# A change to a kernel

A Trainium2 kernel in raw Bass. Each change is traced through the code before it is run; then its result is given, and at the end why.

## The inputs

From the reference program:

~~~python
kernel_name = 'mk_adaln_d1_jaxref_r4_e501ff'
_drawn_inputs = setup_inputs
def setup_inputs(seed: int=0):
    np.random.seed(seed)
    _w = jnp.asarray
    def _L0_attn_setup():
        import jax, jax.numpy as jnp
        import numpy as np
        N_HEAD = 16
        key = jax.random.key(seed)
        k1, k2, k3 = jax.random.split(key, 3)
        B, T, C = (4, 512, 512)
        x = jax.random.normal(k1, (B, T, C), dtype=jnp.float32)
        W_attn = jax.random.normal(k2, (3 * C, C), dtype=jnp.float32) * 0.02
        W_proj = jax.random.normal(k3, (C, C), dtype=jnp.float32) * 0.02
        return {'x': x, 'W_attn': W_attn, 'W_proj': W_proj}
    _L0_attn_in = _L0_attn_setup()
    def _L0_ffn_setup():
        import jax, jax.numpy as jnp
        import numpy as np
        B, P = (32, 64)
        DIMS = [512, 1024, 1024, 512]
        key = jax.random.key(seed)
        ks = jax.random.split(key, 7)
        def lin(k, fan_out, fan_in):
            s = 1.0 / np.sqrt(fan_in)
            return jax.random.uniform(k, (fan_out, fan_in), jnp.float32, -s, s)
        return {'classifier_input': jax.random.normal(ks[0], (B, P, DIMS[0]), jnp.float32), 'W1': lin(ks[1], DIMS[1], DIMS[0]), 'b1': jax.random.uniform(ks[2], (DIMS[1],), jnp.float32, -0.02, 0.02), 'W2': lin(ks[3], DIMS[2], DIMS[1]), 'b2': jax.random.uniform(ks[4], (DIMS[2],), jnp.float32, -0.02, 0.02), 'W3': lin(ks[5], DIMS[3], DIMS[2]), 'b3': jax.random.uniform(ks[6], (DIMS[3],), jnp.float32, -0.02, 0.02)}
    _L0_ffn_in = _L0_ffn_setup()
    _L0_c = _w((lambda *s: np.random.randn(*s).astype(np.float32) * 0.05)(8, 512))
    _L0_wmod = _w((lambda *s: np.random.randn(*s).astype(np.float32) * 0.05)(512, 6 * 512) * 512 ** (-0.5))
    _d = {'L0_attn_x': _L0_attn_in['x'], 'L0_attn_W_attn': _L0_attn_in['W_attn'], 'L0_attn_W_proj': _L0_attn_in['W_proj'], 'L0_ffn_W1': _L0_ffn_in['W1'], 'L0_ffn_b1': _L0_ffn_in['b1'], 'L0_ffn_W2': _L0_ffn_in['W2'], 'L0_ffn_b2': _L0_ffn_in['b2'], 'L0_ffn_W3': _L0_ffn_in['W3'], 'L0_ffn_b3': _L0_ffn_in['b3'], 'L0_c': _L0_c, 'L0_wmod': _L0_wmod}
    _x0 = _d['L0_attn_x']
    _d['L0_attn_x'] = jax.random.normal(jax.random.fold_in(jax.random.key(seed), 1), (8, 512, 512), dtype=_x0.dtype)
    del _x0
    return _d
def setup_inputs(seed=0):
    import zlib
    import numpy as np
    out = dict(_drawn_inputs(seed))
    spreads = {}
    factors = {'L0_attn_W_attn': 8.0,
     'L0_attn_W_proj': 8.0,
     'L0_ffn_W1': 10.56,
     'L0_ffn_b1': 64.0,
     'L0_ffn_b2': 64.0,
     'L0_ffn_b3': 63.723,
     'L0_ffn_W2': 2.973}
    for name, (base, spread) in spreads.items():
        noise = np.random.default_rng([zlib.crc32(name.encode()), seed]).standard_normal(out[name].shape)
        drawn = base * np.exp(spread * noise) if base else spread * noise
        out[name] = jnp.asarray(drawn.astype(out[name].dtype))
    for name, factor in factors.items():
        out[name] = (out[name] * factor).astype(out[name].dtype)
    return out
~~~

## The kernel

This version passes the check below. Parts that the changes do not touch are left out, as marked.

~~~python
from contextlib import ExitStack
import concourse.bass as bass
from concourse import mybir
F32 = mybir.dt.float32
F32R = mybir.dt.float32r
F16 = mybir.dt.float16
BF16 = mybir.dt.bfloat16
ALU = mybir.AluOpType
ACT = mybir.ActivationFunctionType
AX = mybir.AxisListType
P = 128
B, T, C = 8, 512, 512
# ... lines 13 to 16 left out
NT = T // P
# ... lines 18 to 25 left out
VW = 3 * D + 1
# ... lines 27 to 32 left out
class Memory:
    def __init__(self, nc, ctx):
        self.nc, self.ctx = nc, ctx
    def sb(self, name, shape, dt=F32):
        return self.ctx.enter_context(self.nc.sbuf_tensor(name, shape, dt))
    def banks(self, name, n):
        return [self.ctx.enter_context(self.nc.psum_tensor(f"{name}{i}", [P, 512], F32)) for i in range(n)]
    def sem(self, name):
        return self.ctx.enter_context(self.nc.semaphore(name))
# ... lines 42 to 57 left out
BY_QUERY = ((0, 0, 3, 0), (1, 0, 2, 0), (1, 0, 0, 384), (2, 1, 3, 0), (3, 1, 2, 0), (3, 1, 0, 384),
            (4, 0, 1, 0), (4, 1, 1, 256))
BY_KEY = ((0, 0, 0, 0), (1, 0, 3, 0), (1, 0, 1, 128), (2, 1, 0, 0), (3, 1, 3, 0), (3, 1, 1, 128),
# ... lines 61 to 63 left out
def diagonals(bank, u, by_key):
    first = {t: col if by_key else col + P * t for u2, _, t, col in (BY_KEY if by_key else BY_QUERY) if u2 == u}
# ... lines 66 to 103 left out
def attention(nc, mem, x, wqkv_t, c_t, wmod, ident, mod_cols, attn_dram, gate_dram):
# ... lines 105 to 147 left out
    aggr_done, var_ready, rstd_ready, x_norm, mod_ready = (
        mem.sem(n) for n in ("aggr_done", "var_ready", "rstd_ready", "x_norm", "mod_ready"))
# ... lines 150 to 166 left out
    def w_block(tile, k):
        return tile[:, :, W_ORDER[k]:W_ORDER[k] + W_BLOCK]
# ... lines 169 to 172 left out
        column, half = MOD_LOADS[i]
# ... lines 174 to 207 left out
    with nc.Block() as block:
        @block.sync
        def _(sp):
# ... lines 211 to 237 left out
            def slot(b, p, first, more):
# ... lines 239 to 241 left out
                for u in range(UNITS):
# ... lines 243 to 247 left out
                    done = behind(b, p, 4, first)
# ... lines 249 to 259 left out
        def _(pool):
# ... lines 261 to 309 left out
            def slot(b, p, first, more):
                for u in range(UNITS):
                    key = behind(b, p, 2, first)
# ... lines 313 to 316 left out
                    done = behind(b, p, 4, first)
                    if u == 0 and done:
# ... lines 319 to 323 left out
                        nc.gpsimd.tensor_tensor(
                            o[:, g % 2, :, q % 2 * 2 * D:(q % 2 + 1) * 2 * D].rearrange("p t (h d) -> p t h d", h=2),
                            o_sum[:, q % 2], o_rcp[:, q % 2].to_broadcast([P, NT, 2, D]), ALU.mult)\
# ... lines 327 to 333 left out
        def _(act):
# ... lines 335 to 360 left out
            def after_item(n, item, very_first=False):
# ... lines 362 to 370 left out
                elif item[0] == QK:
# ... lines 372 to 374 left out
            def weights_high(k):
                act.wait_ge(raw_in[k], 16)
                nc.scalar.copy(w_block(wqkv[:, 0], k), w_block(raw, k)).then_inc(w_hi, 1)
# ... lines 378 to 386 left out
            def slot(b, p, first, more):
                if first and p == 2:
                    act.wait_ge(gates_out, 16)
                for u in range(UNITS):
                    key = behind(b, p, 2, first)
# ... lines 392 to 405 left out
                    turned = behind(b, p, 1, first)
# ... lines 407 to 416 left out
        def _(dve):
# ... lines 418 to 434 left out
            def normalise(n, tiles):
                dve.wait_ge(rstd_ready, n + 1)
                for t in tiles:
                    nc.vector.tensor_scalar(xt[:, t, :], xt[:, t, :], mean_var[:, t, 0:1], rstd[:, t:t + 1],
                                            ALU.subtract, ALU.mult).then_inc(x_norm, 1)
# ... lines 440 to 467 left out
            def weights_low(k):
                dve.wait_ge(w_hi, k + 1)
                nc.vector.tensor_tensor(w_block(wqkv[:, 1], k), w_block(raw, k), f32(w_block(wqkv[:, 0], k)),
# ... lines 471 to 510 left out
            def gather_output(n, q, hh):
# ... lines 512 to 514 left out
                parts = o_bank[:, 0:NT * VW].rearrange("p (t w) -> p t w", t=NT)
                nc.vector.tensor_reduce(o_sum[:, q % 2, :, hh, :],
                                        parts[:, :, 0:3 * D].rearrange("p t (k d) -> p t d k", k=3),
                                        axis=AX.X, op=ALU.add)
                nc.vector.reciprocal(o_rcp[:, q % 2, :, hh, :], parts[:, :, 3 * D:VW]).then_inc(o_taken, 1)
            def slot(b, p, first, more):
                for u in range(UNITS):
                    if first and p == 1 and u in (0, 2):
                        take_gate(u // 2)
                    turned = behind(b, p, 1, first)
# ... lines 525 to 534 left out
                    weighted = behind(b, p, 3, first)
                    if weighted and u in (2, 4):
                        gather_output(*weighted, u // 2 - 1)
                    if p < PAIRS:
                        bank = score_bank[(UNITS * p + u) % 2]
                        dve.wait_ge(score_done, unit_no(b, p, u) + 1)
                        if u == 4:
                            last = nc.vector.reduce_max(row_max[:, p % 2, :, 1],
                                                        bank[:].rearrange("p (h k) -> p h k", h=2), AX.X)
                        else:
                            for _, hh, t, col in (r for r in BY_QUERY if r[0] == u):
                                last = nc.vector.reduce_max(row_max[:, p % 2, hh, t:t + 1],
                                                            bank[:, col:col + P * (t + 1)], AX.X)
                        last.then_inc(score_taken, 1)
                    key = behind(b, p, 2, first)
# ... lines 550 to 564 left out
        def _(pe):
            def turn(n, c):
                if c == 0:
                    pe.wait_ge(x_norm, NT * (n + 1))
# ... lines 569 to 592 left out
            def do_item(n, item):
# ... lines 594 to 598 left out
                elif item[0] == QK:
# ... lines 600 to 679 left out
            def slot(b, p, first, more):
                if first and p == 2:
                    pe.wait_ge(gate_step, GATE_STEPS)
                    pe.wait_ge(ones_ready, 1 + GROUPS)
                if first and p == 3:
                    pe.wait_ge(mod_taken, 2 * MOD_STEPS)
                for u in range(UNITS):
                    if first and p == 0 and u in (2, 4):
                        gate_rows(u // 2 - 1)
                    key = behind(b, p, 2, first)
# ... lines 690 to 694 left out
                    turned = behind(b, p, 1, first)
# ... lines 696 to 704 left out
                    weighted = behind(b, p, 3, first)
# ... lines 706 to 709 left out
EXPAND, MIDDLE, CONTRACT = range(3)
CHUNKS = 3 * B
STEPS = 7
# ... lines 713 to 716 left out
C11, C12, C21, C22 = range(4)
RAW_OPS = {0: 0, 3: 2, 6: 3}
TEMP_OPS = {4: 0, 5: 1}
MADE_OPS = {0: C11, 3: C21, 5: C22}
SUM_OPS = (2, 4, 1, 6)
X2_AT = {B + 1: (0, 1), B + 2: (2,), B + 3: (3,), B + 4: (4,), B + 5: (5,), B + 6: (6, 7)}
def layer(n):
    return n // B
def op_no(n, s):
    return STEPS * n + s
def sum_no(n, i):
    return 4 * n + i
def done_no(n, s, bank):
    if layer(n) < CONTRACT:
        return 2 * op_no(n, s) + bank
    return 2 * STEPS * CONTRACT * B + op_no(n - CONTRACT * B, s)
U2, U3, Y22, Y21, Y12 = range(5)
def post_no(n, what, bank):
    if layer(n) < CONTRACT:
        return 10 * n + 2 * what + bank
    return 10 * CONTRACT * B + 5 * (n - CONTRACT * B) + what
def p1_no(n, bank):
    return 2 * n + bank if layer(n) < CONTRACT else 2 * CONTRACT * B + n - CONTRACT * B
RELU_ORDER = (C11, C22, C21, C12)
# ... lines 741 to 747 left out
def aux_at(k, s, m):
    return [(kind, k + ahead, i) for kind, ahead, i in AUX_AT.get((s, m), []) if k + ahead < B]
AUX_FIRST = [(kind, 0, i) for kind in (TURNED, PROJ, ROWS) for i in range(4)] \
    + [(TURNED, 1, i) for i in range(4)] + [(PROJ, 1, 0), (PROJ, 1, 1)]
# ... lines 752 to 758 stand in the diff
    with ExitStack() as whole_ctx:
        whole = Memory(mem.nc, whole_ctx).sb(f"{name}_whole", shape)
    return whole, mem.sb(name, shape, F32R)
def mlp(nc, mem, x, attn_dram, gate_dram, y_dram, y2_dram, x2_dram, wproj_t, w1_t, w2_t, w3_t, b1_c, b2_c, b3, ident, mod_cols,
# ... lines 763 to 776 left out
    with ExitStack() as first_ctx:
        first_op = twins(Memory(nc, first_ctx), "late_op0", [P, 2, 4, HB])
    blk = [mem.sb(f"blk{i}", [P, 4, HB]) for i in range(2)]
    with ExitStack() as h2_ctx:
        h2 = Memory(nc, h2_ctx).sb("h2", [P, NC_, T])
    with ExitStack() as sixth_ctx:
        sixth_op = twins(Memory(nc, sixth_ctx), "late_op5", [P, 2, 4, HB])
    blk += [mem.sb(f"blk{i}", [P, 4, HB]) for i in range(2, 4)]
    ring_whole, ring = zip(*(twins(mem, f"op{i}", [P, 2, 4, HB]) for i in range(3)))
    with ExitStack() as seventh_ctx:
        seventh_op = twins(Memory(nc, seventh_ctx), "late_op6", [P, 2, 4, HB])
    temp = [mem.sb(f"op_sum{i}", [P, 4, HB]) for i in range(2)]
    with ExitStack() as expand_ctx:
        emem = Memory(nc, expand_ctx)
# ... lines 791 to 795 left out
        w1_whole, w1 = zip(*(twins(emem, f"w1_{s}", [P, 2, 2, 512]) for s in range(STEPS)))
        ga = emem.sb("gate_attn", [P, 2, C])
        gated = emem.sb("gated", [P, 2, C])
    with ExitStack() as middle_ctx:
        mmem = Memory(nc, middle_ctx)
# ... lines 801 to 809 stand in the diff
        w3_pairs = {s: twins(cmem, f"w3_{s}", [P, 2, 4, HB]) for s in (0, 6, 1, 3, 2, 4)}
        x2t = cmem.sb("x2_tiles", [P, 2, NT, C])
# ... lines 812 to 820 left out
    const_in, gb_in = mem.sem("const_in"), mem.sem("gb_in")
    at_in, proj_in = mem.sem("at_in"), mem.sem("proj_in")
    w1_in = [mem.sem(f"w1_in{i}") for i in range(4)]
    w2_in = [mem.sem(f"w2_in{i}") for i in range(5)]
# ... lines 825 to 830 left out
    y2_out = [mem.sem(f"y2_out{i}") for i in range(STEPS)]
    late_in = [mem.sem(f"late_in{i}") for i in range(STEPS)]
# ... lines 833 to 836 left out
    (w_sum, w_hi, w_ready, att_hi, att_lo, proj_taken, x2_ready, aggr_done, var_ready, rstd_ready, x_norm, rows_act,
     gb_b3_ready, xs_ready, minus_mean, aux_done, op_hi, op_ready, op_sum, prod_done, p1_done, post_done, relu_done, g_done,
     add_done, y_sum, consts) = (mem.sem(n) for n in (
         "w_sum", "mlp_w_hi", "w_ready", "att_hi", "att_lo", "proj_taken", "x2_ready", "mlp_aggr_done",
# ... lines 841 to 843 left out
    def op(n, s):
        if layer(n) == CONTRACT:
            return late[s]
        return ring[op_no(n, s) % 3][:, :, 0:K_TILES[layer(n)], :]
    def op_whole(n, s):
        if layer(n) == CONTRACT:
# ... lines 850 to 861 left out
    def ring_wait(engine, n, s):
        if op_no(n, s) >= 3:
            before = divmod(op_no(n, s) - 3, STEPS)
# ... lines 865 to 867 left out
    def bank_of(n, s, half):
        return acc[SUMS[s]][half if layer(n) < CONTRACT else n % 2]
    def halves(n):
        return range(BANKS[layer(n)])
    def part(tile, n, half):
        return tile[:, half if layer(n) < CONTRACT else n % 2, :]
# ... lines 874 to 879 left out
    def w_block(src, k_half, m_half, k_tiles, width):
        return src.rearrange("(c p) n -> p c n", p=P)[:, k_tiles * k_half:k_tiles * (k_half + 1),
                                                      width * m_half:width * (m_half + 1)]
    with nc.Block() as whole:
        @whole.sync
        def _(sp):
# ... lines 886 to 889 left out
            def load_x(k):
                if k >= 2:
                    sp.wait_ge(x2_out[k % 2], 16 * (k // 2))
                    sp.wait_ge(x_norm, NT * (k - 1))
                sp.dma_start(xt[:, k % 2], rows_of(x, k)).then_inc(x_in[k % 2], 16)
            def load_ga(k):
                if k >= 2:
                    sp.wait_ge(proj_taken, NT * (k - 1))
                sp.dma_start(ga[:, k % 2], gate_dram[k:k + 1, 0:C].to_broadcast([P, C])).then_inc(ga_in[k % 2], 16)
            def load_x2_rows(k):
                if k:
                    sp.wait_ge(xs_out, 16 * k)
                sp.wait_ge(x2_out[k % 2], 16 * (k // 2 + 1))
                sp.dma_start(x2[:], rows_of(x2_dram, k)).then_inc(xs_in, 16)
                if k:
                    sp.wait_ge(gb_b3_ready, k)
                sp.dma_start(gb_row[:], gate_dram[k:k + 1, C:2 * C].to_broadcast([P, C])).then_inc(gb_in, 16)
            def store_x2_rows(k):
                sp.wait_ge(xs_ready, k + 1)
                sp.dma_start(rows_of(x2_dram, k), x2[:]).then_inc(xs_out, 16)
            def load_block(n, i):
# ... lines 911 to 917 left out
                elif i >= 2:
# ... lines 919 to 932 left out
            def load_late(n, s):
                k = n - CONTRACT * B
                if k:
                    sp.wait_ge(prod_done, done_no(n - 1, s, 0) + 1)
                elif s in (0, 5):
                    sp.wait_ge(op_sum, sum_no(n - 1, 3) + 1)
                    sp.wait_ge(op_ready, op_no(n - 1, {0: 0, 5: 6}[s]) + 1)
                elif s == 6:
# ... lines 941 to 953 left out
            sp.dma_start(c11[:], w_block(w1_t, 0, 0, 2, 512)).then_inc(w1_in[0], 16)
            sp.dma_start(u3[:], w_block(w1_t, 0, 1, 2, 512)).then_inc(w1_in[1], 16)
            sp.dma_start(w1_whole[5][:, 1], w_block(w1_t, 1, 1, 2, 512)).then_inc(w1_in[2], 16)
            sp.dma_start(w1_whole[3][:, 1], w_block(w1_t, 1, 0, 2, 512)).then_inc(w1_in[3], 16)
# ... lines 958 to 964 left out
            def expand(n):
# ... lines 966 to 971 left out
                    load_ga(k + 2)
                if n:
# ... lines 974 to 980 stand in the diff
                    load_at(k + 3)
# ... lines 982 to 987 stand in the diff
                    load_block(B, 3)
                    load_block(B, 2)
                if k + 1 < B:
                    store_x2(k + 1)
                store_block(n, C11)
                store_block(n, C22)
                store_block(n, C21)
            def middle(n):
                last = n == CONTRACT * B - 1
# ... lines 997 to 1003 stand in the diff
                else:
                    sp.wait_ge(op_sum, sum_no(n, 3) + 1)
                    sp.wait_ge(op_ready, op_no(n, 0) + 1)
                    sp.dma_start(w3_raw, w_block(w3_t, 0, 1, 4, HB)).then_inc(w3_in[1], 16)
                    sp.wait_ge(prod_done, done_no(n, 0, 1) + 1)
# ... lines 1009 to 1028 stand in the diff
                    load_gate(0)
                    load_gate(1)
                    load_late(n + 1, 6)
# ... lines 1032 to 1037 left out
                for k in extra[1:]:
                    store_x2_rows(k)
                store_made(n, 5)
# ... lines 1041 to 1046 stand in the diff
            def load_gate(k):
                if k >= 2:
                    sp.wait_ge(g_done, 4 * (k - 1))
                sp.dma_start(gb[:, k % 2], gate_dram[k:k + 1, C:2 * C].to_broadcast([P, C])).then_inc(gate_in[k % 2], 16)
# ... lines 1051 to 1060 left out
            def contract(n):
                k = n - CONTRACT * B
# ... lines 1063 to 1093 left out
            for i in range(STEPS):
# ... lines 1095 to 1103 left out
        def _(act):
# ... lines 1105 to 1108 left out
            def normalise(k):
# ... lines 1110 to 1113 left out
                for t in range(NT):
                    nc.scalar.activation(xn[:, t, :], xt[:, k % 2, t, :], ACT.Identity, scale=rstd[:, t:t + 1],
                                         bias=shift[:, t:t + 1]).then_inc(x_norm, 1)
# ... lines 1117 to 1125 left out
            def hi(n, s):
                dst = op(n, s)[:, 0]
                if layer(n) == CONTRACT:
                    act.wait_ge(late_in[s], 16 * (n - CONTRACT * B + 1))
                    nc.scalar.copy(dst, op_whole(n, s)).then_inc(op_hi, 1)
                elif s in RAW_OPS:
                    i = RAW_OPS[s]
                    block_wait(act, n, i)
                    ring_wait(act, n, s)
                    nc.scalar.copy(dst, block(n, i)).then_inc(op_hi, 1)
                elif s in TEMP_OPS:
                    i = TEMP_OPS[s]
                    act.wait_ge(op_sum, sum_no(n, (0, 2)[i]) + 1)
                    ring_wait(act, n, s)
                    nc.scalar.copy(dst, temp_view(n, i)).then_inc(op_hi, 1)
                else:
                    act.wait_ge(op_sum, sum_no(n, (1, 3)[s - 1]) + 1)
                    nc.scalar.copy(dst, op_whole(n, s)).then_inc(op_hi, 1)
            def first_product(n):
                for half in halves(n):
                    act.wait_ge(prod_done, done_no(n, 0, half) + 1)
                    if n >= CONTRACT * B + 2:
                        act.wait_ge(add_done, 4 * (n - 2 - CONTRACT * B) + RELU_ORDER.index(C22) + 1)
                    elif half == 0 and n > B:
                        act.wait_ge(y2_out[5], 16 * min(n - B, B))
                        act.wait_ge(y_sum, 4 * min(n - B, B) - 2)
                    elif half == 0 and n:
                        act.wait_ge(y_out[C22], 16 * n)
                    nc.scalar.copy(part(p1, n, half), bank_of(n, 0, half)[:]).then_inc(p1_done, 1)
            def relu(n, i):
                bias = (b1_cols, b2_cols)[layer(n)]
                for m in range(4):
                    here = made[i][:, m // 2, m % 2 * HB:m % 2 * HB + HB]
                    src = here
                    if i == C11:
                        if m % 2 == 0:
                            act.wait_ge(prod_done, done_no(n, 3, m // 2) + 1)
                        if m == 0 and n > B:
                            act.wait_ge(y2_out[0], 16 * (n - B))
                            act.wait_ge(y_sum, 4 * (n - B) - 1)
                        elif m == 0 and n:
                            act.wait_ge(y_out[C11], 16 * n)
                        src = acc["a"][m // 2][:, m % 2 * HB:m % 2 * HB + HB]
                    elif m % 2 == 0:
                        act.wait_ge(post_done, post_no(n, {C22: Y22, C21: Y21, C12: Y12}[i], m // 2) + 1)
                    f = 4 * BLOCKS[i][0] + m
                    nc.scalar.activation(here, src, ACT.Relu, bias=bias[:, f:f + 1]).then_inc(relu_done, 1)
# ... lines 1173 to 1177 left out
            def w1_hi(s):
# ... lines 1179 to 1181 left out
                else:
                    act.wait_ge(w_sum, SUMS_W1)
                    act.wait_ge(w1_in[3], 16)
                    nc.scalar.copy(w1[s][:, 0], w1_whole[s][:, 1]).then_inc(w_hi, 1)
            def w2_hi(s):
                for half in range(2):
                    c = slice(2 * half, 2 * half + 2)
# ... lines 1189 to 1195 stand in the diff
                        act.wait_ge(w2_in[4], 16)
                    elif s == 6:
                        act.wait_ge(prod_done, done_no(B - 1, 5, 1) + 1)
# ... lines 1199 to 1205 stand in the diff
                nc.scalar.copy(w3[s][:, 0], w3_whole[s][:, 1]).then_inc(w_hi, 1)
            for half in range(2):
                proj_hi(half)
# ... lines 1209 to 1214 left out
            hi(0, 0)
            for c in range(NC_):
                turned_hi(1, c)
            for s in range(1, STEPS):
                w1_hi(s)
            hi(0, 1)
            act.wait_ge(const_in, 32)
            def expand(n):
                k = n
                last = k == B - 1
                hi(n, 2)
                if n:
                    relu(n - 1, C12)
# ... lines 1228 to 1233 stand in the diff
                hi(n, 5)
                for c in (2, 3):
                    if k + 2 < B:
                        turned_hi(k + 2, c)
                if k + 1 < B:
                    normalise(k + 1)
                relu(n, C11)
                hi(n, 6)
# ... lines 1242 to 1274 stand in the diff
                if n == CONTRACT * B - 1:
                    for s in range(3):
                        w3_hi(s)
                relu(n, C22)
                hi(n + 1, 0)
                if n == CONTRACT * B - 1:
                    for s in range(3, STEPS):
                        w3_hi(s)
                relu(n, C21)
                hi(n + 1, 1)
            def contract(n):
# ... lines 1286 to 1293 stand in the diff
                    hi(n + 1, 1)
            for k in range(B):
# ... lines 1296 to 1301 left out
        def _(dve):
# ... lines 1303 to 1328 left out
            def minus_means(k):
                dve.wait_ge(rstd_ready, k + 1)
                if k:
                    dve.wait_ge(x_norm, NT * k)
                nc.vector.scalar_tensor_tensor(out=shift[:], in0=mean_var[:, :, 0], scalar=-1.0, in1=rstd[:],
                                               op0=ALU.mult, op1=ALU.mult).then_inc(minus_mean, 1)
            def first_op_sum(n):
                block_wait(dve, n, 1)
                block_wait(dve, n, 0)
# ... lines 1338 to 1348 stand in the diff
                dve.wait_ge(op_sum, sum_no(n, 1) + 1)
                nc.vector.tensor_tensor(temp_view(n, 1), op_whole(n, 1), block(n, 2), ALU.subtract).then_inc(op_sum, 1)
            def third_op_sum(n):
                ring_wait(dve, n, 2)
                nc.vector.tensor_tensor(op_whole(n, 2), block(n, 3), block(n, 1), ALU.subtract).then_inc(op_sum, 1)
            def late_sums(n, which):
                k = n - B
                if which == 0:
                    dve.wait_ge(relu_done, relu_no(n, C12, 3) + 1)
                    if k:
                        dve.wait_ge(y2_out[2], 16 * k)
                    nc.vector.tensor_tensor(s3[:], c11[:], u2[:], ALU.subtract).then_inc(y_sum, 1)
                    dve.wait_ge(y_sum, 4 * k + 1)
                    nc.vector.tensor_tensor(u2[:], u2[:], p1[:], ALU.add).then_inc(y_sum, 1)
                else:
                    dve.wait_ge(y_sum, 4 * k + 2)
                    if k:
                        dve.wait_ge(y2_out[1], 16 * k)
                    nc.vector.tensor_tensor(s2[:], u2[:], c11[:], ALU.subtract).then_inc(y_sum, 1)
                    dve.wait_ge(y_sum, 4 * k + 3)
                    if k:
                        dve.wait_ge(y2_out[6], 16 * k)
                    nc.vector.tensor_tensor(s4[:], u3[:], s2[:], ALU.subtract).then_inc(y_sum, 1)
            def add_bias_rows(k):
                dve.wait_ge(gb_in, 16 * (k + 2))
                if k:
                    dve.wait_ge(xs_ready, k)
                nc.vector.tensor_tensor(gb_b3[:], gb_row[:], b3_rows[:], ALU.mult).then_inc(gb_b3_ready, 1)
                dve.wait_ge(xs_in, 16 * (k + 1))
                dve.wait_ge(gb_b3_ready, k + 1)
                nc.vector.tensor_tensor(x2[:], x2[:], gb_b3[:].unsqueeze(1).broadcast_to([P, NT, C]), ALU.add)\
                    .then_inc(xs_ready, 1)
            def lo(n, s):
                whole_value = op_whole(n, s)
                if layer(n) < CONTRACT:
                    if s in RAW_OPS:
                        whole_value = block(n, RAW_OPS[s])
                    elif s in TEMP_OPS:
                        whole_value = temp_view(n, TEMP_OPS[s])
                dve.wait_ge(op_hi, op_no(n, s) + 1)
                nc.vector.tensor_tensor(op(n, s)[:, 1], whole_value, f32(op(n, s)[:, 0]), ALU.subtract)\
                    .then_inc(op_ready, 1)
            def buffer_free(n, i):
                if n >= CONTRACT * B + 2:
                    dve.wait_ge(add_done, 4 * (n - 2 - CONTRACT * B) + RELU_ORDER.index(i) + 1)
                elif n > B:
                    chunks = min(n - B, B)
                    if i == C12:
                        dve.wait_ge(y2_out[4], 16 * chunks)
                        dve.wait_ge(y_sum, 4 * chunks - 1)
                    else:
                        dve.wait_ge(y2_out[{C21: 3, C11: 0}[i]], 16 * chunks)
                        dve.wait_ge(y_sum, 4 * chunks)
                elif n:
                    dve.wait_ge(y_out[i], 16 * n)
            def second_sum(n):
                for half in halves(n):
                    dve.wait_ge(prod_done, done_no(n, 1, half) + 1)
                    dve.wait_ge(p1_done, p1_no(n, half) + 1)
                    if half == 0:
                        buffer_free(n, C12)
                    nc.vector.tensor_tensor(part(u2, n, half), bank_of(n, 1, half)[:], part(p1, n, half), ALU.add)\
                        .then_inc(post_done, 1)
            def third_sum(n):
                for half in halves(n):
                    dve.wait_ge(prod_done, done_no(n, 2, half) + 1)
                    dve.wait_ge(post_done, post_no(n, U2, half) + 1)
                    if half == 0:
                        buffer_free(n, C21)
# ... lines 1418 to 1431 left out
            def make_c12(n):
                for half in halves(n):
                    dve.wait_ge(prod_done, done_no(n, 6, half) + 1)
                    nc.vector.tensor_tensor(part(u2, n, half), part(u2, n, half), bank_of(n, 6, half)[:], ALU.add)\
                        .then_inc(post_done, 1)
# ... lines 1437 to 1445 left out
            def w1_sums():
                dve.wait_ge(w1_in[0], 16)
                dve.wait_ge(w1_in[1], 16)
                nc.vector.tensor_tensor(w1_whole[2][:, 1], c11[:], u3[:], ALU.subtract).then_inc(w_sum, 1)
                dve.wait_ge(w1_in[2], 16)
                nc.vector.tensor_tensor(w1_whole[4][:, 1], w1_whole[5][:, 1], u3[:], ALU.add).then_inc(w_sum, 1)
                dve.wait_ge(w_sum, 2)
                nc.vector.tensor_tensor(w1_whole[1][:, 1], w1_whole[4][:, 1], c11[:], ALU.subtract).then_inc(w_sum, 1)
                dve.wait_ge(w1_in[3], 16)
                dve.wait_ge(w_sum, 3)
# ... lines 1456 to 1467 stand in the diff
                elif step == 1:
                    dve.wait_ge(w2_in[0], 16)
                    dve.wait_ge(w_sum, SUMS_W1 + 2)
                    for c in (0, 2):
                        nc.vector.tensor_tensor(s2w[:, c:c + 2], s1[:, c:c + 2], a11[:, c:c + 2], ALU.subtract)\
                            .then_inc(w_sum, 1)
                elif step == 2:
                    dve.wait_ge(x2_out[(B - 1) % 2], 16 * (B // 2))
                    dve.wait_ge(x_norm, NT * B)
                    for c in (0, 2):
                        nc.vector.tensor_tensor(s3w[:, c:c + 2], a11[:, c:c + 2], a21[:, c:c + 2], ALU.subtract)\
                            .then_inc(w_sum, 1)
                else:
                    dve.wait_ge(w2_in[3], 16)
                    dve.wait_ge(w_sum, SUMS_W1 + 4)
                    dve.wait_ge(aux_done, AUX_NO[(ROWS, B - 1, 3)] + 1)
                    for c in (0, 2):
                        nc.vector.tensor_tensor(s4w[:, c:c + 2], a12[:, c:c + 2], s2w[:, c:c + 2], ALU.subtract)\
                            .then_inc(w_sum, 1)
            def w3_sum(step):
                n = CONTRACT * B - 1
                b11, b21, b22 = (w3_whole[s][:, 1] for s in (0, 3, 6))
                t1, t2, t3, t4 = (w3_whole[s][:, 1] for s in (4, 1, 2, 5))
                if step == 0:
# ... lines 1492 to 1494 left out
                    nc.vector.tensor_tensor(t1, w3_raw, b11, ALU.subtract).then_inc(w_sum, 1)
                    dve.wait_ge(w3_in[3], 16)
                    nc.vector.tensor_tensor(t3, b22, w3_raw, ALU.subtract).then_inc(w_sum, 1)
                    dve.wait_ge(w_sum, SUMS_W2 + 1)
                    nc.vector.tensor_tensor(t2, b22, t1, ALU.subtract).then_inc(w_sum, 1)
                else:
                    dve.wait_ge(prod_done, done_no(n, 3, 1) + 1)
# ... lines 1502 to 1509 stand in the diff
                    nc.vector.tensor_tensor(w2[s][:, 1, c], value, f32(w2[s][:, 0, c]), ALU.subtract)\
                        .then_inc(w_ready, 1)
            def w3_lo(s):
                dve.wait_ge(w_hi, W_NO[(CONTRACT, s)] + 1)
                nc.vector.tensor_tensor(w3[s][:, 1], w3_whole[s][:, 1], f32(w3[s][:, 0]), ALU.subtract)\
                    .then_inc(w_ready, 1)
            def gate(n, i):
                k = n - CONTRACT * B
# ... lines 1518 to 1521 left out
                if i == C11:
                    dve.wait_ge(prod_done, done_no(n, 3, 0) + 1)
                    dve.wait_ge(gate_in[k % 2], 16 * (k // 2 + 1))
                    buffer_free(n, C11)
                    src = bank_of(n, 3, 0)[:].rearrange("p (m n) -> p m n", n=HB)
                else:
                    dve.wait_ge(post_done, post_no(n, {C22: Y22, C21: Y21, C12: Y12}[i], 0) + 1)
                nc.vector.tensor_tensor(dst, src, rows, ALU.mult).then_inc(g_done, 1)
            def add_gated(n, i):
                k = n - CONTRACT * B
                if i == C11:
# ... lines 1533 to 1552 left out
            first_op_sum(0)
            lo(0, 0)
            for c in range(NC_):
                turned_lo(1, c)
            for s in range(1, STEPS):
                w1_lo(s)
            def expand(n):
                k = n
                rows, turn, last = k + 1 < B, k + 2 < B, k == B - 1
                if n:
# ... lines 1563 to 1587 stand in the diff
                lo(n, 4)
                if rows:
                    add_rows(k + 1, 3)
# ... lines 1591 to 1597 left out
                third_sum(n)
                if rows:
                    minus_means(k + 1)
# ... lines 1601 to 1642 stand in the diff
                if last:
                    w3_sum(0)
                lo(n, 5)
                if n == B:
                    w2_lo(6)
                lo(n, 6)
                for k in extra[1:]:
                    add_bias_rows(k)
                if n == B:
                    w2_lo(5)
                if last:
                    w3_sum(1)
                    for s in range(2):
                        w3_lo(s)
                make_c22(n)
                lo(n + 1, 0)
                if last:
                    for s in range(2, 4):
# ... lines 1661 to 1681 stand in the diff
                lo(n, 5)
                gate(n, C11)
                add_gated(n, C11)
                lo(n, 6)
                make_c22(n)
                gate(n, C22)
                add_gated(n, C22)
                if n + 1 < CHUNKS:
                    lo(n + 1, 0)
# ... lines 1691 to 1696 stand in the diff
                middle(B + k)
            for k in range(B):
                contract(2 * B + k)
            make_c12(CHUNKS - 1)
            gate(CHUNKS - 1, C12)
            add_gated(CHUNKS - 1, C12)
        @whole.tensor
        def _(pe):
# ... lines 1705 to 1731 left out
            def turn_rows(k, c):
                bank = aux_bank[AUX_NO[(ROWS, k, c)] % 2]
                if c == 0:
                    pe.wait_ge(x_norm, NT * (k + 1))
# ... lines 1736 to 1742 left out
            def sum_free(n, s, half):
                if s == 0 and n:
                    if layer(n) < CONTRACT:
                        pe.wait_ge(relu_done, relu_no(n - 1, C11, 2 * half + 1) + 1)
                    elif n < CONTRACT * B + 2:
                        pe.wait_ge(relu_done, relu_no(CONTRACT * B - 1, C11, 3) + 1)
                    else:
                        pe.wait_ge(g_done, 4 * (n - 2 - CONTRACT * B) + 1)
                if s in (1, 2) and n:
                    what = (Y12, Y21)[s - 1]
                    if layer(n) < CONTRACT:
                        pe.wait_ge(post_done, post_no(n - 1, what, half) + 1)
                    elif n < CONTRACT * B + 2:
                        pe.wait_ge(post_done, post_no(CONTRACT * B - 1, what, n - CONTRACT * B) + 1)
                    else:
                        pe.wait_ge(post_done, post_no(n - 2, what, 0) + 1)
# ... lines 1759 to 1762 left out
            def product(n, s):
                where, tiles = layer(n), K_TILES[layer(n)]
                if n % B == 0:
                    pe.wait_ge(w_ready, W_NO[(where, s, 1) if where == MIDDLE else (where, s)] + 1)
                pe.wait_ge(op_ready, op_no(n, s) + 1)
                data = op(n, s)
                for m in range(M_TILES[where]):
# ... lines 1770 to 1773 left out
                    for c in range(tiles):
                        for i, (wl, dl) in enumerate(TERMS):
# ... lines 1776 to 1778 left out
                            if where == CONTRACT:
# ... lines 1780 to 1792 left out
            for n in range(CHUNKS):
                for s in range(STEPS):
                    product(n, s)
def kernel(L0_attn_x, L0_attn_W_attn, L0_attn_W_proj, L0_ffn_W1, L0_ffn_b1, L0_ffn_W2, L0_ffn_b2, L0_ffn_W3,
# ... lines 1797 to 1800 left out
    arrays = {
        "x": L0_attn_x, "wqkv_t": np.asarray(L0_attn_W_attn).T, "wproj_t": np.asarray(L0_attn_W_proj).T,
        "w1_t": np.asarray(L0_ffn_W1).T, "b1_c": np.asarray(L0_ffn_b1).reshape(NF, P).T,
        "w2_t": np.asarray(L0_ffn_W2).T, "b2_c": np.asarray(L0_ffn_b2).reshape(NF, P).T,
        "w3_t": np.asarray(L0_ffn_W3).T, "b3": np.asarray(L0_ffn_b3).reshape(1, C),
# ... lines 1806 to 1814 left out
    y2_dram = nc.dram_tensor("y2_dram", (B, STEPS, P, 2 * T), F32, kind="Internal").ap()
# ... lines 1816 to 1820 left out
~~~

## The check

Each version is built for the chip and then run in the instruction-level simulator with its race detector on. The run must end, and the outputs must be finite and agree with the reference within bounds. A version can fail by a data race, a semaphore race, a deadlock, NaN or inf, wrong values, a read of memory that it has not written, or a refusal by the build. The simulator fills memory that was never written with NaN and refuses most reads of bytes that still belong to an earlier tile. The race detector takes semaphore waits and drains, with what follows from them, as order. Queue order serves between TensorE's matmuls and transposes, except in the row-tile case below; on another engine it does not order a compute instruction's write after an earlier compute instruction's read, whatever the distance. It also counts as data races, when nothing orders them, two engines on one PSUM bank and 32-partition quadrant, reads included; two matmuls from different row tiles of one tiling mode into one bank and quadrant; and two Pool instructions in which different Q7 cores both read or both write the same 16 partitions, the cores being counted from each operand's start partition. A wait on an engine's compute instruction covers its earlier compute instructions. Most reads of SBUF or PSUM bytes last written under another tensor's name are refused, padding included.

## Change 1, to the kernel above

~~~diff
--- before.py
+++ after.py
@@ -752,7 +752,7 @@
 AUX = AUX_FIRST + [item for k in range(B) for s in range(STEPS) for m in range(4) for item in aux_at(k, s, m)]
 AUX_NO = {item: i for i, item in enumerate(AUX)}
 W_NEED = [("proj", 0), ("proj", 1)] + [(EXPAND, s) for s in range(STEPS)] \
-    + [(MIDDLE, s, half) for s in (0, 1, 4, 2, 3, 6, 5) for half in range(2)] + [(CONTRACT, s) for s in range(STEPS)]
+    + [(MIDDLE, s, half) for s in (4, 0, 1, 2, 3, 6, 5) for half in range(2)] + [(CONTRACT, s) for s in range(STEPS)]
 W_NO = {item: i for i, item in enumerate(W_NEED)}
 SUMS_W1, SUMS_W2, SUMS_W3 = 4, 12, 16
 def twins(mem, name, shape):
@@ -801,9 +801,11 @@
         w2_pairs = {s: twins(mmem, f"w2_{s}", [P, 2, 4, 512]) for s in (0, 1, 2, 5, 4, 3, 6)}
         w2_whole, w2 = ({s: pair[i] for s, pair in w2_pairs.items()} for i in range(2))
         s3, s2, s4 = (mmem.sb(f"y_sum{i}", [P, 2, 512]) for i in (3, 2, 4))
-        x2 = mmem.sb("x2_rows", [P, NT, C])
         gb_row = mmem.sb("gate_mlp_row", [P, C])
         b3_rows = mmem.sb("b3_rows", [P, C])
+        with ExitStack() as raw_ctx:
+            w2_raw = Memory(nc, raw_ctx).sb("w2_raw", [P, 4, 512])
+        x2 = mmem.sb("x2_rows", [P, NT, C])
         gb_b3 = mmem.sb("gate_b3", [P, C])
     with ExitStack() as contract_ctx:
         cmem = Memory(nc, contract_ctx)
@@ -974,7 +976,6 @@
                     store_block(n - 1, C12)
                 if k == B - 2:
                     sp.wait_ge(aux_done, proj_aux(B - 1, 3))
-                    sp.dma_start(w2_whole[0][:, 0], w_block(w2_t, 0, 1, 4, 512)).then_inc(w2_in[1], 16)
                     sp.dma_start(w2_whole[0][:, 1], w_block(w2_t, 0, 0, 4, 512)).then_inc(w2_in[0], 16)
                     sp.dma_start(w2_whole[1][:, 0], w_block(w2_t, 1, 0, 4, 512)).then_inc(w2_in[3], 16)
                 if k + 3 < B:
@@ -982,6 +983,7 @@
                 if k + 3 == B:
                     sp.wait_ge(aux_done, AUX_NO[(TURNED, B - 1, 3)] + 1)
                     sp.dma_start(w2_whole[5][:, 1], w_block(w2_t, 1, 1, 4, 512)).then_inc(w2_in[2], 16)
+                    sp.dma_start(w2_raw[:], w_block(w2_t, 0, 1, 4, 512)).then_inc(w2_in[1], 16)
                 if k == B - 1:
                     sp.wait_ge(prod_done, done_no(n, 3, 1) + 1)
                     sp.dma_start(w2_whole[3][:, 1], w_block(w2_t, 1, 0, 4, 512)).then_inc(w2_in[4], 16)
@@ -997,7 +999,6 @@
                 extra = X2_AT.get(n, ())
                 if n == B:
                     store_block(n - 1, C12)
-                    sp.dma_start(b3_rows[:], b3.to_broadcast([P, C])).then_inc(gb_in, 16)
                 if not last:
                     load_block(n + 1, 0)
                     load_block(n + 1, 1)
@@ -1009,20 +1010,18 @@
                     sp.dma_start(w3_whole[0][:, 1], w_block(w3_t, 0, 0, 4, HB)).then_inc(w3_in[0], 16)
                     sp.dma_start(w3_whole[6][:, 1], w_block(w3_t, 1, 1, 4, HB)).then_inc(w3_in[3], 16)
                 for k in extra[:1]:
-                    load_x2_rows(k)
+                    store_x2_rows(k)
                 if n > B:
                     for s in SUM_OPS:
                         store_sum(n - 1, s)
+                for k in extra[1:]:
+                    load_x2_rows(k)
                 if last:
                     sp.wait_ge(prod_done, done_no(n, 1, 1) + 1)
                     sp.dma_start(w3_whole[3][:, 1], w_block(w3_t, 1, 0, 4, HB)).then_inc(w3_in[2], 16)
                     load_late(n + 1, 0)
                 else:
                     load_block(n + 1, 2)
-                for k in extra[:1]:
-                    store_x2_rows(k)
-                for k in extra[1:]:
-                    load_x2_rows(k)
                 store_made(n, 0)
                 if last:
                     sp.wait_ge(prod_done, done_no(n, 3, 1) + 1)
@@ -1041,6 +1040,10 @@
                 if last:
                     load_late(n + 1, 2)
                 store_made(n, 3)
+                if n == B:
+                    sp.dma_start(b3_rows[:], b3.to_broadcast([P, C])).then_inc(gb_in, 16)
+                for k in X2_AT.get(n + 1, ())[:1]:
+                    load_x2_rows(k)
                 if last:
                     load_x2(0)
                     load_x2(1)
@@ -1189,7 +1192,12 @@
                     src = w2_whole[s][:, 1, c]
                     if s == 4:
                         act.wait_ge(prod_done, done_no(B - 1, 1, 1) + 1)
+                        act.wait_ge(w_sum, SUMS_W1 + 2)
                         src = w2_whole[2][:, 0, c]
+                    elif s == 0:
+                        act.wait_ge(w_sum, SUMS_W1 + 4)
+                    elif s == 1:
+                        act.wait_ge(w_sum, SUMS_W2)
                     elif s == 2:
                         act.wait_ge(w_ready, W_NO[(MIDDLE, 4, 1)] + 1)
                     elif s == 3:
@@ -1199,7 +1207,6 @@
                         src = w2_whole[5][:, 0, c]
                     elif s == 5:
                         act.wait_ge(w_ready, W_NO[(MIDDLE, 6, 1)] + 1)
-                    act.wait_ge(w_sum, SUMS_W2 if s else SUMS_W2 - 2)
                     nc.scalar.copy(w2[s][:, 0, c], src).then_inc(w_hi, 1)
             def w3_hi(s):
                 act.wait_ge(w_sum, SUMS_W3)
@@ -1228,6 +1235,8 @@
                 first_product(n)
                 hi(n, 3)
                 hi(n, 4)
+                if last:
+                    w2_hi(4)
                 for c in (0, 1):
                     if k + 2 < B:
                         turned_hi(k + 2, c)
@@ -1242,33 +1251,36 @@
                 for c in (0, 1):
                     if k + 1 < B:
                         modulate(k + 1, c)
-                relu(n, C22)
                 if last:
                     w2_hi(0)
+                relu(n, C22)
                 hi(n + 1, 0)
                 for c in (2, 3):
                     if k + 1 < B:
                         modulate(k + 1, c)
-                relu(n, C21)
                 if last:
                     w2_hi(1)
-                hi(n + 1, 1)
+                    hi(n + 1, 1)
+                    relu(n, C21)
+                    w2_hi(2)
+                else:
+                    relu(n, C21)
+                    hi(n + 1, 1)
             def middle(n):
                 hi(n, 2)
-                relu(n - 1, C12)
                 if n == B:
-                    w2_hi(4)
+                    w2_hi(3)
+                else:
+                    relu(n - 1, C12)
                 first_product(n)
                 hi(n, 3)
                 if n == B:
-                    w2_hi(2)
+                    relu(n - 1, C12)
                 hi(n, 4)
-                if n == B:
-                    w2_hi(3)
                 hi(n, 5)
-                relu(n, C11)
                 if n == B:
                     w2_hi(6)
+                relu(n, C11)
                 hi(n, 6)
                 if n == B:
                     w2_hi(5)
@@ -1286,8 +1298,12 @@
                 hi(n, 2)
                 if n == CONTRACT * B:
                     relu(n - 1, C12)
-                first_product(n)
-                for s in range(3, STEPS):
+                    hi(n, 3)
+                    first_product(n)
+                else:
+                    first_product(n)
+                    hi(n, 3)
+                for s in range(4, STEPS):
                     hi(n, s)
                 if n + 1 < CHUNKS:
                     hi(n + 1, 0)
@@ -1338,11 +1354,12 @@
                 if n:
                     dve.wait_ge(op_ready, op_no(n - 1, 4) + 1)
                 nc.vector.tensor_tensor(temp_view(n, 0), block(n, 1), block(n, 0), ALU.subtract).then_inc(op_sum, 1)
-            def second_op_sums(n):
+            def second_op_sum(n):
                 block_wait(dve, n, 3)
                 ring_wait(dve, n, 1)
                 dve.wait_ge(op_sum, sum_no(n, 0) + 1)
                 nc.vector.tensor_tensor(op_whole(n, 1), block(n, 3), temp_view(n, 0), ALU.subtract).then_inc(op_sum, 1)
+            def sixth_op_sum(n):
                 block_wait(dve, n, 2)
                 if n:
                     dve.wait_ge(op_ready, op_no(n - 1, 5) + 1)
@@ -1456,12 +1473,14 @@
                 nc.vector.tensor_tensor(w1_whole[6][:, 1], w1_whole[3][:, 1], w1_whole[1][:, 1], ALU.subtract)\
                     .then_inc(w_sum, 1)
             def w2_sum(step):
-                a11, a21, a22, a12 = w2_whole[0][:, 1], w2_whole[0][:, 0], w2_whole[5][:, 1], w2_whole[1][:, 0]
-                s1, s2w, s3w, s4w = w2_whole[2][:, 0], w2_whole[1][:, 1], w2_whole[2][:, 1], w2_whole[5][:, 0]
+                a11, a21, a22 = w2_whole[0][:, 1], w2_raw[:], w2_whole[5][:, 1]
+                s1, s2w, s3w = w2_whole[2][:, 0], w2_whole[1][:, 1], w2_whole[2][:, 1]
+                a12, s4w = w2_whole[1][:, 0], w2_whole[5][:, 0]
                 if step == 0:
                     dve.wait_ge(w2_in[2], 16)
                     dve.wait_ge(w2_in[1], 16)
                     dve.wait_ge(x2_out[(B - 2) % 2], 16 * (B // 2))
+                    dve.wait_ge(x_norm, NT * (B - 1))
                     for c in (0, 2):
                         nc.vector.tensor_tensor(s1[:, c:c + 2], a21[:, c:c + 2], a22[:, c:c + 2], ALU.add)\
                             .then_inc(w_sum, 1)
@@ -1502,8 +1521,8 @@
                     dve.wait_ge(w3_in[2], 16)
                     dve.wait_ge(w_sum, SUMS_W2 + 3)
                     nc.vector.tensor_tensor(t4, t2, b21, ALU.subtract).then_inc(w_sum, 1)
-            def w2_lo(s):
-                for half in range(2):
+            def w2_lo(s, parts=(0, 1)):
+                for half in parts:
                     c = slice(2 * half, 2 * half + 2)
                     value = {4: w2_whole[2][:, 0], 6: w2_whole[5][:, 0]}.get(s, w2_whole[s][:, 1])[:, c]
                     dve.wait_ge(w_hi, W_NO[(MIDDLE, s, half)] + 1)
@@ -1563,25 +1582,26 @@
                     make_c12(n - 1)
                 if rows:
                     gate_rows(k + 1, 0)
-                second_op_sums(n)
+                second_op_sum(n)
+                sixth_op_sum(n)
+                lo(n, 1)
                 third_op_sum(n)
-                lo(n, 1)
                 if rows:
                     add_rows(k + 1, 0)
                     gate_rows(k + 1, 1)
                     row_stats(k + 1, 0)
                     add_rows(k + 1, 1)
                 lo(n, 2)
-                if last:
-                    w2_sum(1)
+                if k == B - 2:
+                    w2_sum(0)
                 if rows:
                     gate_rows(k + 1, 2)
                     row_stats(k + 1, 1)
                     add_rows(k + 1, 2)
+                if last:
+                    w2_sum(3)
                 lo(n, 3)
                 second_sum(n)
-                if last:
-                    w2_sum(2)
                 if rows:
                     row_stats(k + 1, 2)
                     gate_rows(k + 1, 3)
@@ -1601,42 +1621,50 @@
                 if turn:
                     turned_lo(k + 2, 2)
                 lo(n, 5)
+                if k == B - 2:
+                    w2_sum(1)
                 if last:
-                    w2_sum(3)
+                    w2_lo(4)
                 if turn:
                     turned_lo(k + 2, 3)
                 lo(n, 6)
+                if last:
+                    w2_lo(0, (0,))
                 make_c22(n)
+                if k == B - 2:
+                    w2_sum(2)
+                first_op_sum(n + 1)
                 if last:
-                    w2_lo(0)
-                first_op_sum(n + 1)
+                    w2_lo(0, (1,))
                 lo(n + 1, 0)
+                if last:
+                    second_op_sum(n + 1)
+                    w2_lo(1)
+                    lo(n + 1, 1)
+                    make_c12(n)
                 make_c21(n)
-                if k == B - 2:
-                    w2_sum(0)
                 if last:
-                    w2_lo(1)
-                    second_op_sums(n + 1)
+                    sixth_op_sum(n + 1)
+                    third_op_sum(n + 1)
+                    w2_lo(2)
             def middle(n):
                 extra, last = X2_AT.get(n, ()), n == CONTRACT * B - 1
-                make_c12(n - 1)
-                third_op_sum(n)
-                lo(n, 1)
+                if n > B:
+                    make_c12(n - 1)
+                    lo(n, 1)
+                    third_op_sum(n)
                 lo(n, 2)
+                for k in extra[:1]:
+                    add_bias_rows(k)
                 if n == B:
-                    w2_lo(4)
-                    w2_lo(2)
+                    w2_lo(3)
                 else:
                     late_sums(n - 1, 0)
                 lo(n, 3)
                 if n > B:
                     late_sums(n - 1, 1)
                 second_sum(n)
-                if n == B:
-                    w2_lo(3)
                 lo(n, 4)
-                for k in extra[:1]:
-                    add_bias_rows(k)
                 if not last:
                     first_op_sum(n + 1)
                 third_sum(n)
@@ -1661,21 +1689,26 @@
                         w3_lo(s)
                 make_c21(n)
                 if last:
-                    for s in range(4, STEPS):
-                        w3_lo(s)
+                    w3_lo(4)
                 else:
-                    second_op_sums(n + 1)
+                    second_op_sum(n + 1)
+                    sixth_op_sum(n + 1)
             def contract(n):
+                first = n == CONTRACT * B
+                if first:
+                    lo(n, 1)
                 make_c12(n - 1)
-                if n == CONTRACT * B:
-                    late_sums(n - 1, 0)
-                    late_sums(n - 1, 1)
-                else:
+                if not first:
                     gate(n - 1, C12)
                     add_gated(n - 1, C12)
-                lo(n, 1)
                 lo(n, 2)
+                if first:
+                    late_sums(n - 1, 0)
                 lo(n, 3)
+                if first:
+                    late_sums(n - 1, 1)
+                    w3_lo(5)
+                    w3_lo(6)
                 second_sum(n)
                 lo(n, 4)
                 third_sum(n)
@@ -1691,6 +1724,8 @@
                 make_c21(n)
                 gate(n, C21)
                 add_gated(n, C21)
+                if n + 1 < CHUNKS:
+                    lo(n + 1, 1)
             for k in range(B):
                 expand(k)
             for k in range(B):
~~~

### Trace

1. The hunks, in order.
- `W_NEED`: middle-layer order becomes 4,0,1,2,3,6,5, which renumbers `W_NO` for `w_hi` and `w_ready`.
- Memory: new `w2_raw` [P,4,512] (8 KiB) shares its place with `x2`; `gb_row` and `b3_rows` move ahead of it.
- SP expand: the a21 load moves from `w2_whole[0][:, 0]` to `w2_raw` at k=5, still on `w2_in[1]`.
- SP middle: `b3_rows` load, `load_x2_rows` and `store_x2_rows` move (`gb_in`, `xs_in`, `xs_out`).
- Act `w2_hi`: the common wait on `w_sum` is replaced by separate ones for s = 4, 0 and 1.
- Act expand/middle/contract: `w2_hi`, `hi`, `relu` and `first_product` are reordered.
- DVE: `second_op_sums` is split in two; `w2_sum` reads `w2_raw` and gains an `x_norm` wait; `w2_lo` takes parts.
- DVE expand: `w2_sum` steps 0, 1, 2 go to k=6 and step 3 to k=7; at k=7 `make_c12(n)` goes before `make_c21(n)`, and the op sums and `lo(n + 1, 1)` are pulled forward.
- DVE middle/contract: `add_bias_rows`, `late_sums`, `w3_lo` and `lo(·,1)` move.

2. Does the issue order still follow `W_NEED`? Act issues 4, 0, 1, 2 in expand(7), then 3, 6, 5 in middle(8). DVE issues `w2_lo(4)`, `w2_lo(0, (0,))`, `w2_lo(0, (1,))`, 1, 2, then 3, 6, 5. Both match. For w3, `w3_lo(4)` comes in middle(15), and 5 and 6 in contract(16). That order matches too.

3. `w_sum` counts: `SUMS_W1` = 4; steps 0, 1, 2 give 6, 8, 10 and step 3 gives 12 = `SUMS_W2`. `w2_hi(4)` reads s1 and waits for 6. `w2_hi(0)` waits for 8. `w2_hi(1)` overwrites a12 = `w2_whole[1][:, 0]` and waits for 12, after s4w has read it. a11 is overwritten by `w2_lo(0)` in expand(7), and s3w read it in expand(6). Is that read finished? DVE has since waited on `op_hi` for hi copies of chunk 7, and those waited on later DVE `op_sum` increments, which cover the earlier read. Closed.

4. `w2_sum(2)` in expand(6) waits `x_norm` ≥ 32 and `x2_out[1]` ≥ 64. `normalise(7)` is issued by Act in expand(6) after `hi(n, 5)`, and DVE's `minus_means(7)` comes earlier in that trip. `store_x2(7)` sits in SP's expand(6). The visible waits form no cycle.

5. `w2_raw`: its DMA adds to `w2_in[1]`, and step 0 waits `dve.wait_ge(w2_in[1], 16)` before reading. The bytes are written under that name. `x2` takes the place only at the end of middle(8), after SP waits that depend on much later DVE work. What the expand layout holds there is on left-out lines (791 to 795), so nothing is claimed about it. The footprint of `mmem` is unchanged, since the two 8 KiB tiles coincide.

6. Rows traffic: load 0 ends middle(8). Middle(9) does store 0, load 1, store 1, load 2; middle(10) does store 2, load 3; middle(14) does store 6, load 7, store 7. Each `load_x2_rows(k)` waits `xs_out` ≥ 16k, which an already issued store supplies. For k=0, `add_bias_rows` waits `gb_in` ≥ 32, which needs both the b3 and the gate DMA in full. `store_x2_rows(0)` blocks SP before `store_sum(8, ·)`; DVE reaches `add_bias_rows(0)` before `late_sums(8, 0)`, so neither holds the other.

7. The swap in DVE expand(7). The new code issues:
`second_op_sum(n + 1)`, `w2_lo(1)`, `lo(n + 1, 1)`, `make_c12(n)`, then `make_c21(n)`.
For every other n < 16, `make_c21(n)` precedes `make_c12(n)`. Both feed the counting semaphore `post_done`; `make_c12` prints `.then_inc(post_done, 1)` for each half. The numbering is `U2, U3, Y22, Y21, Y12 = range(5)` with `10 * n + 2 * what + bank`, and no hunk touches it.

8. Do the waits still name the right increments for n=7? After chunks 0 to 6 the count is 70. U2 brings 72, U3 brings 74, Y22 brings 76. `make_c12(7)` half 0 now gives 77 and half 1 gives 78; `make_c21(7)` then gives 79 and 80.
`relu(7, C21)` waits `post_no(n, Y21, m // 2) + 1`: 70+6+0+1 = 77 for m=0 and 78 for m=2. Both are met by `make_c12(7)`, before either half of `make_c21(7)` has run.

9. Does something else hold Act back? Its sequence in the last expand is `w2_hi(1)`, `hi(n + 1, 1)`, `relu(n, C21)`, `w2_hi(2)`. `w2_hi(1)` needs `w_sum` 12, long met. `hi(8, 1)` waits `op_sum` from `second_op_sum(8)`, issued before `make_c12(7)`. `relu` C21 itself has only the `post_done` wait. `lo(8, 1)` needs `hi(8, 1)`, so Act has reached the relu by the time DVE runs `make_c12(7)`.
The relu reads and writes `made[C21]` in place (`src = here`). The body of `make_c21` is left out, but relu's wait on Y21 shows that it produces the value in that tile. No wait orders that DVE write with the Act access. On timing, Act starts at count 77 while DVE still has `make_c12` half 1 and all of `make_c21` to do.

10. Could another name hide this, such as a post count keyed on the last chunk? `post_no` is printed whole and has no such case. `relu(7, C12)` waits for 79, which comes after `make_c12` anyway. PE's `sum_free(8, 2)` waits for 77, but PE has waited for 79 and 80 at s=1 under Y12, so that side is ordered.
Is it a semaphore race? All the `post_done` increments printed are DVE's, in one queue; the wait is met by a definite increment, only the wrong one. The result is an unordered pair on SBUF.

11. Deadlock on the way? `make_c12(7)` waits product (7, 6), which needs `lo(7, 6)`, issued earlier. `third_op_sum(8)` has `ring_wait` on operation (8,2)−3 = (7,6), already waited for. `relu(7, C12)` follows `hi(8, 3)` on Act; that copy needs ring operation (8,0) done, and PE's product (8, 0) needs `relu_done` for C11 of chunk 7, which is earlier. No cycle is visible.

12. Contract: `lo(n + 1, 0)` then `lo(n + 1, 1)` keep `op_ready` order, and Act issues `hi(n + 1, 0)` and `hi(n + 1, 1)` likewise. `late_sums(15, 1)` still precedes `second_sum(16)`, which overwrites u2. No fault shows.

13. The weighing. Memory reuse, weight order and rows traffic hold on the printed lines. The exchange of `make_c12(7)` and `make_c21(7)` without renumbering Y21 and Y12 lets `relu(7, C21)` through at 77, unordered with the DVE instruction that makes C21 of chunk 7. The missing order is present on every schedule, so the race detector should report it before any value comparison. The forecast is a data race.

Verdict before the run: it fails with a data race (chance of passing: 5 in 100).

### Result

The version failed with a data race.

~~~text
RaceCondition: Single-core race (core 0)
READ(op0_whole) without proper synchronization with prior op WRITE(op0) which is DVE instruction #1562, but this READ is only synchronized with DVE instructions through #1559.
Prior Instruction I-16231 : DVE TensorTensor wait:S[op_hi]>=58 out=[dt.float32r@op0_set+1024:[[2048, 128], [1, 1024]]] in=[dt.float32@op0_whole_set+1024:[[2048, 128], [1, 1024]], dt.float32@op0_set:[[2048, 128], [1, 1024]]] op=AluOpType.subtract  update:S[op_ready]++1
Current Instruction I-16245 : DVE TensorTensor wait:S[op_sum]>=34 out=[dt.float32@op_sum1_set:[[1024, 128], [1, 1024]]] in=[dt.float32@op0_whole_set+1024:[[2048, 128], [1, 1024]], dt.float32@blk2_set:[[1024, 128], [1, 1024]]] op=AluOpType.subtract  update:S[op_sum]++1
~~~

## Trying a fix

The prior line waits `op_hi` ≥ 58 = 7·8+1+1, so DVE #1562 is `lo(8, 1)`, writing the low part into `op0`. The current line waits `op_sum` ≥ 34 = 4·8+1+1, so it is `sixth_op_sum(8)`, reading the unsplit value through `op0_whole` at the same offset. Its wait covers DVE only through #1559. The change put `lo(n + 1, 1)` before `sixth_op_sum(n + 1)` in the last expand; elsewhere the sum comes first. A wait after `lo` would order a read of destroyed data, so the sum must come before `lo(n + 1, 1)`; here it moves up beside `second_op_sum(n + 1)`. Steps 7 to 9 found a separate misordering there: `post_no` puts Y21 before Y12, so `make_c21(7)` must supply counts 77 and 78; `make_c12(7)` moves behind it.

~~~diff
--- before.py
+++ after.py
@@ -1640,10 +1640,10 @@
                 if last:
                     second_op_sum(n + 1)
+                    sixth_op_sum(n + 1)
                     w2_lo(1)
                     lo(n + 1, 1)
-                    make_c12(n)
                 make_c21(n)
                 if last:
-                    sixth_op_sum(n + 1)
+                    make_c12(n)
                     third_op_sum(n + 1)
                     w2_lo(2)
~~~

The sixth sum now reads the whole value before `lo(8, 1)` replaces it, and `op_sum` keeps its numbering. `post_done` 77 and 78 again mean Y21, 79 and 80 Y12. The new early wait is for block 2 of chunk 8, which SP loads right after block 3, before chunk 7's stores; its waits are likely met by earlier work. The remaining risk is a hidden fault in the reused memory of `w2_raw` and the rows tiles. A pass is likely. Chance of passing: 77 in 100.

The patched version passed the check.

The run confirms the two moves together: the version passes, though it was not run on a chip. The early sum cures the reported race. Putting `make_c12(7)` behind `make_c21(7)` was not tested alone, and no run showed that race. Of what the change set out to do, the patch gives up the place of `make_c12(7)` ahead of `make_c21(7)` and the late place of `sixth_op_sum(8)`; the forecast on block 2 rested partly on left-out load waits.

## Why change 1 failed

By the check, DVE queue order does not stand for a wait; by the code, `lo` destroys the whole value that the sum needs. The old `second_op_sums` kept both sums together, ahead of `lo(n, 1)`. A chip would likely be harmed too: the sum would take the low part for the whole. The Trainium skill, page "VectorE: DVE Perf Modes", measured stale reads only between consecutive instructions; here `make_c12` stands between.

The trace in hindsight. Right by a wrong cause. The trace rested on steps 7 to 10, the exchange of `make_c12(7)` and `make_c21(7)`; the message names another pair, `lo(8, 1)` and `sixth_op_sum(8)`. The trace's counts hold: 76 after Y22, `relu(7, C21)` let through at 77. That race is likely real, but no run showed it, and it rests partly on the left-out body of `make_c21`. The patched version removes it by restoring the order of the two. Step 13 is false in "Memory reuse, weight order and rows traffic hold on the printed lines" only for the bytes that `op0` and `op0_whole` share: the whole value there was read after `lo` overwrote it. The reuse that step 5 weighed, `w2_raw` with `x2`, is kept by the patched version, which passes. Step 9 listed the early `lo(8, 1)` but never asked who still read `op_whole(8, 1)`.

To carry over. When a change moves an instruction that overwrites a value in place, or one of that value's readers, list every remaining reader of the old value under each name of its bytes, above all in a trip that has its own order.
